# A change to a kernel

A Trainium2 kernel in raw Bass. Each change is traced through the code before it is run; then its result is given, and at the end why.

## The inputs

From the reference program:

~~~python
kernel_name = 'mk_gnn_preln_d2_gnn_r32_9a7814'
~~~

The reference program's inputs, by name, type and shape:

~~~text
x: float32 [50000, 128]
src: int32 [25000]
dst: int32 [25000]
edge_attr_128: float32 [25000, 128]
L0_gnn_W: float32 [128, 128]
L0_gnn_b: float32 [128]
L0_gnn_eps: float32 [1]
L1_gnn_u: float32 [16, 128]
L1_gnn_W1: float32 [128, 512]
L1_gnn_b1: float32 [128]
L1_gnn_W2: float32 [128, 384]
L1_gnn_b2: float32 [128]
~~~

## The kernel

This version passes the check below. Parts that the changes do not touch are left out, as marked.

~~~python
from contextlib import ExitStack
import concourse.bass as bass
from concourse import mybir
ALU = mybir.AluOpType
ACT = mybir.ActivationFunctionType
AX = mybir.AxisListType
F32 = mybir.dt.float32
I32 = mybir.dt.int32
P = 128
ROWS = 4
BATCH = P * ROWS
PAIR = 2 * P
UNROLL = 4
BAND_BELOW = 2
BAND_ABOVE = 2
LN_EPS = 1e-5
class Plan:
    def __init__(self, count, dense0=None, edge0=None):
        self.count, self.dense0, self.edge0 = count, dense0, edge0
        ends = [b + count for b in (dense0, edge0) if b is not None]
        self.steps = max(ends)
    def has_dense(self, s):
        return self.dense0 is not None and self.dense0 <= s < self.dense0 + self.count
    def has_edge(self, s):
        return self.edge0 is not None and self.edge0 <= s < self.edge0 + self.count
    def pattern(self, tick, reach):
        near = []
        for s in range(tick - reach, tick + reach + 1):
            near.append((self.has_dense(s), self.has_edge(s),
                         self.dense0 is not None and s == self.dense0 + self.count - 1,
                         self.edge0 is not None and s == self.edge0 + self.count - 1))
        return near
class Step:
    def __init__(self, plan, turn, slot, known):
        self.plan, self.turn, self.slot, self.known = plan, turn, slot, known
    def at(self, offset):
        s = self.slot + offset
        return Step(self.plan, self.turn + s // UNROLL, s % UNROLL, self.known + offset)
    @property
    def number(self):
        return self.turn * UNROLL + self.slot
    @property
    def dense(self):
        return self.plan.has_dense(self.known)
    @property
    def edge(self):
        return self.plan.has_edge(self.known)
    @property
    def batch(self):
        return self.number - self.plan.dense0
    @property
    def pair(self):
        return self.number - self.plan.edge0
    @property
    def last_batch(self):
        return self.known == self.plan.dense0 + self.plan.count - 1
    @property
    def last_pair(self):
        return self.known == self.plan.edge0 + self.plan.count - 1
def count_before(step, start, per=1):
    return (step.number - start) * per
def uses_of_slot(step, start):
    first = start + (step.known - start) % UNROLL
    return (step.number - first) // UNROLL + 1 if isinstance(step.turn, int) else \
        step.turn + (step.slot - first) // UNROLL + 1
def run_steps(eng, plan, body, reach=5):
    tick, end = -reach, plan.steps + reach
    while tick < end:
        run = tick
        while run < end and plan.pattern(run, reach) == plan.pattern(tick, reach):
            run += 1
        start = tick + (-tick) % UNROLL
        turns = max(0, (run - start) // UNROLL)
        if turns >= 2 and tick >= 0:
            for s in range(tick, start):
                body(Step(plan, s // UNROLL, s % UNROLL, s))
            with eng.Fori(start // UNROLL, start // UNROLL + turns) as turn:
                for slot in range(UNROLL):
                    body(Step(plan, turn, slot, start + slot))
            tick = start + UNROLL * turns
        else:
            body(Step(plan, tick // UNROLL, tick % UNROLL, tick))
            tick += 1
def gnn_kernel(nc, x, src, dst, edge_attr, W0, b0, eps, u, W1, b1, W2, b2, out):
    N, D = x.shape
    E = src.shape[0]
    assert D == P
    n_batch = -(-N // BATCH)
    n_pair = -(-E // PAIR)
# ... lines 90 to 94 left out
    tail_edges = E - (n_pair - 1) * PAIR
    assert P < tail_edges < PAIR
    pad_edges = n_pair * PAIR - E
    x1_dram = nc.dram_tensor("x1_scratch", (N + 2 * P, D), F32, kind="Internal").ap()
    agg_dram = nc.dram_tensor("agg_scratch", (N + 2 * P, D), F32, kind="Internal").ap()
    dst_dram = nc.dram_tensor("dst_padded", (n_pair * PAIR,), I32, kind="Internal").ap()
    src_dram = nc.dram_tensor("src_padded", (n_pair * PAIR,), I32, kind="Internal").ap()
    with ExitStack() as ctx:
        def sb(name, shape, dt=F32):
            return ctx.enter_context(nc.sbuf_tensor(name, shape, dt))
        def sem(name):
            return ctx.enter_context(nc.semaphore(name))
        ident = sb("ident", [P, P])
# ... lines 108 to 116 left out
        dst_f = sb("dst_f", [P, n_pair, 2])
        to_dump = sb("to_dump", [P, n_pair, 2])
        index = sb("index", [P, n_pair, 6], I32)
        same = sb("same", [P, n_pair, 3 * P])
        fast = sb("fast", [1, 1], I32)
        X = sb("X", [P, UNROLL, 8, P])
        H = sb("H", [P, 2, 8, P])
        stats = sb("stats", [P, 2, 8, 6])
        total = sb("total", [P, 2, 8])
# ... lines 126 to 145 left out
        bank = [ctx.enter_context(nc.psum_tensor(f"bank{i}", [P, 4, P], F32)) for i in range(8)]
# ... lines 147 to 153 left out
        brow = H[0:1, 1, 0:2, :]
        pad_dst = sb("pad_dst", [1, pad_edges], I32)
        pad_src = sb("pad_src", [1, pad_edges], I32)
        dump_i = sb("dump_i", [P, 2], I32)
        dump_f = sb("dump_f", [P, 2])
        base_i = sb("base_i", [P, 1], I32)
        base_f = sb("base_f", [P, 1])
        bound = sb("bound", [P, 4])
        ok = sb("ok", [P, 1])
        ones_col = sb("ones_col", [P, 1])
        zero_row = H[:, 0, 1, :]
        with ExitStack() as setup:
            def ssem(name):
                return ctx.enter_context(nc.semaphore(name))
# ... lines 168 to 172 left out
            dump_zeroed = ssem("dump_zeroed")
            consts = ssem("consts")
            dve_consts = ssem("dve_consts")
            pairs_f = ssem("pairs_f")
            turned = ssem("turned")
            w_ready = ssem("w_ready")
            biased = ssem("biased")
            chain = ssem("chain")
            counted = ssem("counted")
            block = setup.enter_context(nc.Block())
            @block.sync
            def _(sp):
                sp.dma_start(w1_in[:, :, :], W1.rearrange("o (c k) -> o c k", c=4)).then_inc(weights_in, 16)
                sp.dma_start(w2_in[:, 0:3, :], W2.rearrange("o (c k) -> o c k", c=3)).then_inc(weights_in, 16)
                sp.dma_start(w0_edge[:, :], W0).then_inc(weights_in, 16)
                with nc.allow_non_contiguous_dma(reason="one vector, a number to a partition"):
                    sp.dma_start(u_col[:, :], u[0:1, :].rearrange("a d -> d a")).then_inc(weights_in, 16)
                sp.dma_start(eps_col[:, :], eps.rearrange("(a d) -> a d", a=1).partition_broadcast(P)).then_inc(weights_in, 16)
                for r in range(ROWS):
                    sp.dma_start(b0_row[:, r, :], b0.rearrange("(a d) -> a d", a=1)).then_inc(rows_in, 16)
                sp.dma_start(brow[:, 0, :], b1.rearrange("(a d) -> a d", a=1)).then_inc(rows_in, 16)
                sp.dma_start(brow[:, 1, :], b2.rearrange("(a d) -> a d", a=1)).then_inc(rows_in, 16)
                sp.dma_start(dst_dram[0:E], dst).then_inc(padded, 16)
                sp.dma_start(src_dram[0:E], src).then_inc(padded, 16)
                sp.wait_ge(pads_ready, 2)
                sp.dma_start(dst_dram[E:n_pair * PAIR], pad_dst[0:1, :]).then_inc(padded, 16)
                sp.dma_start(src_dram[E:n_pair * PAIR], pad_src[0:1, :]).then_inc(padded, 16)
                sp.wait_ge(padded, 64)
                for t, of in enumerate((src_dram, dst_dram)):
                    sp.dma_start(pair_i[t], of.rearrange("(q h e) -> q h e", h=2, e=P)).then_inc(pairs_in, 16)
                sp.wait_ge(dve_consts, 4)
                for h in range(2):
                    sp.dma_start(x1_dram[N + h * P:N + (h + 1) * P, :], zero_row).then_inc(dump_zeroed, 16)
                for h in range(2):
                    sp.dma_start(agg_dram[N + h * P:N + (h + 1) * P, :], zero_row).then_inc(dump_zeroed, 16)
                sp.wait_ge(dump_zeroed, 64)
            @block.gpsimd
            def _(pool):
                nc.gpsimd.iota(pad_dst[:, :], pattern=[[1, pad_edges]], base=N + 2 * P - pad_edges,
                               channel_multiplier=0).then_inc(pads_ready, 1)
                nc.gpsimd.memset(pad_src[:, :], 0).then_inc(pads_ready, 1)
                nc.gpsimd.iota(dump_i[:, :], pattern=[[P, 2]], base=N, channel_multiplier=1).then_inc(consts, 1)
                nc.gpsimd.iota(base_i[:, :], pattern=[[0, 1]], base=0, channel_multiplier=BATCH).then_inc(consts, 1)
                pool.wait_ge(dve_consts, 2)
                nc.gpsimd.affine_select(out=ident[:, :], in_=ident[:, :], compare_op=ALU.not_equal, fill=1.0,
                                        base=0, pattern=[[-1, P]], channel_multiplier=1).then_inc(consts, 1)
                nc.gpsimd.affine_select(out=later[:, :], in_=later[:, :], compare_op=ALU.is_gt, fill=0.0,
                                        base=0, pattern=[[1, PAIR]], channel_multiplier=-1).then_inc(consts, 1)
            @block.tensor
            def _(pe):
                pe.wait_ge(consts, 4)
                pe.wait_ge(weights_in, 80)
                for c in range(4):
                    nc.tensor.transpose(bank[0][:, c, :], w1_in[:, c, :], ident[:, :])
                for c in range(3):
                    last = nc.tensor.transpose(bank[1][:, c, :], w2_in[:, c, :], ident[:, :])
                last.then_inc(turned, 1)
                pe.wait_ge(pairs_f, 2)
                for t in range(2):
                    for h in range(2):
                        last = nc.tensor.transpose(bank[2][:, 2 * t + h, 0:n_pair], pair_f[t][:, h, :],
                                                   ident[0:n_pair, 0:n_pair])
                last.then_inc(turned, 1)
                pe.wait_ge(w_ready, 3)
                pe.wait_ge(rows_in, 16 * (ROWS + 2))
                pe.wait_ge(dve_consts, 5)
                for c, wu in enumerate((w1T[:, 3, :], w2T[:, 2, :])):
                    nc.tensor.matmul(bank[3][:, c, :], u_wide, wu, start=True, stop=False)
                    last = nc.tensor.matmul(bank[3][:, c, :], ones_row[:, :], brow[:, c, :], start=False, stop=True)
                last.then_inc(biased, 1)
                pe.wait_ge(chain, 6)
                nc.tensor.matmul(bank[4][0:1, 0, 0:1], ok[0:n_pair, :], ones_col[0:n_pair, :],
                                 start=True, stop=True).then_inc(counted, 1)
            @block.vector
            def _(dve):
                nc.vector.memset(ident[:, :], 0.0).then_inc(dve_consts, 1)
                nc.vector.memset(later[:, :], 1.0).then_inc(dve_consts, 1)
                nc.vector.memset(ones_col[:, :], 1.0).then_inc(dve_consts, 1)
                nc.vector.memset(zero_row, 0.0).then_inc(dve_consts, 1)
                nc.vector.memset(ones_row[:, :], 1.0).then_inc(dve_consts, 1)
                nc.vector.memset(eps_ln[:, :], LN_EPS).then_inc(dve_consts, 1)
                dve.wait_ge(pairs_in, 32)
                for t in range(2):
                    nc.vector.tensor_copy(pair_f[t], pair_i[t]).then_inc(pairs_f, 1)
                dve.wait_ge(consts, 4)
                nc.vector.tensor_copy(dump_f[:, :], dump_i[:, :]).then_inc(chain, 1)
                nc.vector.tensor_copy(base_f[:, :], base_i[:, :]).then_inc(chain, 1)
                dve.wait_ge(pairs_f, 2)
                nc.vector.tensor_reduce(bound[0:n_pair, 0:1], pair_f[1], AX.XY, ALU.max).then_inc(chain, 1)
                nc.vector.tensor_reduce(bound[0:n_pair, 1:2], pair_f[1], AX.XY, ALU.min).then_inc(chain, 1)
                dve.wait_ge(chain, 4)
                nc.vector.tensor_scalar(bound[0:n_pair, 2:3], bound[0:n_pair, 0:1], base_f[0:n_pair, :],
                                        float((BAND_ABOVE + 1) * BATCH), ALU.subtract, ALU.is_lt).then_inc(chain, 1)
                dve.wait_ge(chain, 5)
                nc.vector.tensor_scalar(bound[0:n_pair, 3:4], bound[0:n_pair, 1:2], base_f[0:n_pair, :],
                                        float(-BAND_BELOW * BATCH), ALU.subtract, ALU.is_ge).then_inc(w_ready, 1)
                dve.wait_ge(w_ready, 1)
                nc.vector.tensor_tensor(ok[0:n_pair, :], bound[0:n_pair, 2:3], bound[0:n_pair, 3:4],
                                        ALU.mult).then_inc(chain, 1)
                dve.wait_ge(weights_in, 80)
                nc.vector.tensor_scalar(u_wide, zero_row, u_col[:, :], None, ALU.add).then_inc(w_ready, 1)
                nc.vector.tensor_scalar(eps_col[:, :], eps_col[:, :], 1.0, None, ALU.add).then_inc(chain, 1)
                dve.wait_ge(turned, 1)
                nc.vector.tensor_copy(w1T[:, :, :], bank[0][:, :, :])
                nc.vector.tensor_copy(w2T[:, :, :], bank[1][:, 0:3, :]).then_inc(w_ready, 1)
                dve.wait_ge(chain, 7)
                nc.vector.tensor_scalar(w0_node[:, :], w0_edge[:, :], eps_col[:, :], None, ALU.mult)
                dve.wait_ge(turned, 2)
                for t in range(2):
                    for h in range(2):
                        nc.vector.tensor_copy(index[:, :, 2 * t + h], bank[2][:, 2 * t + h, 0:n_pair])
                for h in range(2):
                    last = nc.vector.tensor_copy(dst_f[:, :, h], bank[2][:, 2 + h, 0:n_pair])
                last.then_inc(chain, 1)
                dve.wait_ge(chain, 8)
                for h in range(2):
                    nc.vector.tensor_scalar(to_dump[:, :, h], dst_f[:, :, h], -1.0, dump_f[:, h:h + 1],
                                            ALU.mult, ALU.add)
                dve.wait_ge(biased, 1)
                for r in range(2):
                    nc.vector.tensor_copy(c1_row[:, r, :], bank[3][0:1, 0, :])
                for r in range(ROWS):
                    nc.vector.tensor_copy(c2_fill[:, r, :], bank[3][:, 1, :])
                dve.wait_ge(counted, 1)
                nc.vector.tensor_scalar(fast[:, :], bank[4][0:1, 0, 0:1], float(n_pair) - 0.5, None,
                                        ALU.is_ge).then_inc(chain, 1)
                dve.wait_ge(chain, 9)
        def node_rows(table, step):
            if step.last_batch:
                rows = table[N - tail_nodes:N, :].rearrange("(p r) d -> p r d", r=tail_rows)
                return rows, tail_parts, tail_rows
            rows = table[bass.ds(step.batch * BATCH, BATCH), :].rearrange("(p r) d -> p r d", r=ROWS)
            return rows, P, ROWS
        def normalised(step, second):
            lo = 0 if step.dense else 4
            hi = (8 if second else 6) if step.edge else 4
            return lo, hi
        semaphores = {}
        def layer_phase(name, second, fast_plan, slow_plan, fill=False):
            with ExitStack() as scope:
                def psem(what, of=None):
                    key = f"{of or layer}_{what}"
                    if key not in semaphores:
                        semaphores[key] = ctx.enter_context(nc.semaphore(key))
                    return semaphores[key]
# ... lines 318 to 321 left out
                agg_loaded = [psem(f"agg_loaded{i}") for i in range(2)]
                stored = [psem(f"stored{i}") for i in range(2)]
                filled = psem("filled")
                scattered = psem("scattered")
                staged = psem("staged")
                placed = psem("placed")
                same_ready = psem("same_ready")
# ... lines 329 to 350 left out
                n_src = 4 if second else 2
                gather_from = x1_dram if second else x
                scatter_to = agg_dram if second else x1_dram
                def both_plans(eng, program):
                    flag = eng.value_load(fast[0:1, 0:1])
                    if slow_plan is None or fast_plan is None:
                        with eng.If(flag != 0 if slow_plan is None else flag == 0):
                            program(slow_plan or fast_plan)
                    else:
                        with eng.If(flag != 0):
                            program(fast_plan)
                        with eng.Else():
                            program(slow_plan)
                block = scope.enter_context(nc.Block())
                @block.sync
                def _(sp):
                    def program(plan):
                        d0, e0 = plan.dense0, plan.edge0
                        def tick(now):
                            ahead = now.at(3)
                            if ahead.dense:
                                if now.at(-1).dense:
                                    sp.wait_ge(node_out_ready, count_before(now, d0))
                                rows, parts, r = node_rows(x1_dram if second else x, ahead)
                                sp.dma_start(X[0:parts, ahead.slot, 0:r, :], rows).then_inc(x_in[ahead.slot], 16)
                            ahead = now.at(2)
                            if ahead.edge and second:
                                if now.at(-2).edge:
                                    sp.wait_ge(edge_flipped, count_before(now.at(-1), e0))
                                if ahead.last_pair:
                                    first = (n_pair - 1) * PAIR
                                    sp.dma_start(attr[:, ahead.slot, 0, :], edge_attr[first:first + P, :])\
                                      .then_inc(side_in[ahead.slot], 16)
                                    sp.dma_start(attr[0:tail_edges - P, ahead.slot, 1, :],
                                                 edge_attr[first + P:E, :]).then_inc(side_in[ahead.slot], 16)
                                else:
                                    rows = edge_attr[bass.ds(ahead.pair * PAIR, PAIR), :]
                                    sp.dma_start(attr[:, ahead.slot, :, :], rows.rearrange("(h e) d -> e h d", h=2))\
                                      .then_inc(side_in[ahead.slot], 16)
                            if ahead.edge and not second:
                                if now.at(-2).edge:
                                    sp.wait_ge(same_ready, count_before(now.at(-1), e0))
                                row = dst_dram[bass.ds(ahead.pair * PAIR, PAIR)].rearrange("(a e) -> a e", a=1)
                                sp.dma_start(dst_row[:, ahead.slot, :], row.partition_broadcast(P))\
                                  .then_inc(side_in[ahead.slot], 16)
                            if now.dense and not second:
                                rows, parts, r = node_rows(agg_dram, now)
                                sp.dma_start(rows, c2_fill[0:parts, 0:r, :]).then_inc(filled, 16)
                            done = now.at(-1)
                            if done.dense:
                                sp.wait_ge(node_out_ready, count_before(now, d0))
                                rows, parts, r = node_rows(out if second else x1_dram, done)
                                sp.dma_start(rows, node_out[0:parts, done.slot % 2, 0:r, :])\
                                  .then_inc(stored[done.slot % 2], 16)
                            if now.dense and second:
                                if e0 is not None:
                                    last_pair = now.at(BAND_ABOVE - d0 + e0)
                                    sp.wait_ge(scattered, count_before(last_pair.at(1), e0, 32) if last_pair.edge
                                               else 32 * n_pair)
                                if now.at(-2).dense:
                                    sp.wait_ge(z_link, count_before(now.at(-1), d0))
                                rows, parts, r = node_rows(agg_dram, now)
                                sp.dma_start(agg_in[0:parts, now.slot % 2, 0:r, :], rows)\
                                  .then_inc(agg_loaded[now.slot % 2], 16)
                        run_steps(sp, plan, tick)
                        if d0 is not None:
                            for s in range(2):
                                sp.wait_ge(stored[s], 16 * len(range(s, n_batch, 2)))
                            if not second:
                                sp.wait_ge(filled, 16 * n_batch)
                    both_plans(sp, program)
                @block.gpsimd
                def _(pool):
                    def program(plan):
                        d0, e0 = plan.dense0, plan.edge0
                        if e0 is None:
                            return
                        def tick(now):
                            done = now.at(-3 if second else -2)
                            if done.edge:
                                pool.wait_ge(edge_out_ready, count_before(done.at(1), e0))
                                pool.wait_ge(placed, count_before(done.at(1), e0))
                                if done.at(-1).edge:
                                    pool.wait_ge(scattered, count_before(done, e0, 32))
                                if d0 is not None and not second:
                                    reach = e0 - BAND_ABOVE
                                    whole = done.at(-reach)
                                    if whole.dense:
                                        pool.wait_ge(stored[whole.slot % 2], slot2_uses(whole, d0) * 16)
                                        pool.wait_ge(stored[1 - whole.slot % 2], slot2_uses(whole.at(-1), d0) * 16)
                                    else:
                                        for s in range(2):
                                            pool.wait_ge(stored[s], 16 * len(range(s, n_batch, 2)))
                                pool.sem_inc(pool_passed, 1)
                                for h in range(2):
                                    nc.gpsimd.indirect_dma_start(
                                        out=scatter_to[:, :],
                                        out_offset=bass.IndirectOffsetOnAxis(
                                            ap=scatter_at[:, done.slot, h:h + 1], axis=0),
                                        in_=edge_out[:, done.slot % 2, h, :], in_offset=None,
                                        compute_op=ALU.add).then_inc(scattered, 16)
                            ahead = now.at(3)
                            if ahead.edge:
                                pool.wait_ge(staged, count_before(ahead.at(1), e0))
                                if now.at(-1).edge:
                                    pool.wait_ge(h_ready, count_before(now, 0))
                                pool.sem_inc(pool_passed, 1)
                                for c in range(n_src):
                                    nc.gpsimd.indirect_dma_start(
                                        out=X[:, ahead.slot, 4 + c, :], out_offset=None,
                                        in_=gather_from[:, :],
                                        in_offset=bass.IndirectOffsetOnAxis(
                                            ap=gather_at[:, ahead.slot, c:c + 1], axis=0))\
                                        .then_inc(edge_in[ahead.slot], 16)
                        run_steps(pool, plan, tick)
                        pool.wait_ge(scattered, 32 * n_pair)
                    both_plans(pool, program)
                @block.vector
                def _(dve):
                    def program(plan):
                        d0, e0 = plan.dense0, plan.edge0
                        def tick(now):
# ... lines 473 to 482 left out
                            if done.dense and second:
                                dve.wait_ge(agg_loaded[w], slot2_uses(done, d0) * 16)
                                nc.vector.tensor_tensor(node_out[:, w, :, :], bank[6][:, :, :], agg_in[:, w, :, :],
                                                        ALU.add).then_inc(z_link, 1)
                                dve.wait_ge(z_link, count_before(now, d0))
                                nc.vector.scalar_tensor_tensor(out=node_out[:, w, :, :], in0=node_out[:, w, :, :],
# ... lines 489 to 492 left out
                            if older.edge and second:
                                dve.wait_ge(projected, count_before(now.at(-1), e0))
                                if now.at(-4).edge:
                                    dve.wait_ge(scattered, count_before(now.at(-3), e0, 32))
                                nc.vector.tensor_copy(edge_out[:, older.slot % 2, :, :], bank[4][:, 0:2, :])\
                                    .then_inc(edge_out_ready, 1)
                            if done.edge and second:
                                if now.at(-5).edge:
                                    dve.wait_ge(scattered, count_before(now.at(-4), e0, 32))
                                nc.vector.tensor_copy(scatter_at[:, done.slot, :],
                                                      index[:, bass.ds(done.pair, 1), 4:6]
                                                      .rearrange("p a c -> p (a c)")).then_inc(placed, 1)
# ... lines 505 to 548 left out
                            if has_far:
                                dve.wait_ge(stat_link, count_before(far, 0, 3) + 2)
                                nc.vector.scalar_tensor_tensor(out=gap[:, q, lo:hi], in0=gap[:, q, lo:hi],
                                                               scalar=P / 4.0, in1=gap[:, q, lo:hi],
                                                               op0=ALU.mult, op1=ALU.mult).then_inc(stat_link, 1)
                            if compare:
                                nc.vector.tensor_tensor_reduce(masked[:, PAIR:PAIR + P], eq[:, PAIR:], later[:, 0:P],
                                                               1.0, 0.0, ALU.mult, ALU.add, n_later[:, v, 1:2])\
                                    .then_inc(idx_link, 1)
                            if has_far:
                                dve.wait_ge(stat_link, count_before(far.at(1), 0, 3))
                                nc.vector.tensor_tensor(spread[:, q, lo:hi], spread[:, q, lo:hi],
                                                        gap[:, q, lo:hi], ALU.add).then_inc(mv_ready, 1)
                            if compare:
                                dve.wait_ge(idx_link, count_before(near, e0, 3) + 1)
# ... lines 564 to 568 left out
                                nc.vector.reciprocal(rstd[:, q, lo:hi], sd[:, q, lo:hi]).then_inc(rstd_link, 1)
                            if compare:
                                if now.at(-3).edge:
                                    dve.wait_ge(scattered, count_before(now.at(-2), e0, 32))
                                dve.wait_ge(idx_link, count_before(near, e0, 3) + 2)
                                nc.vector.tensor_tensor(scatter_at[:, near.slot, :], moved[:, :], mine, ALU.add)\
                                    .then_inc(placed, 1)
                                nc.vector.tensor_tensor(row, moved[:, :], mine, ALU.add).then_inc(idx_link, 1)
                            if has_far:
                                dve.wait_ge(rstd_link, count_before(far.at(1), 0))
                                nc.vector.scalar_tensor_tensor(out=nmr[:, q, lo:hi], in0=total[:, q, lo:hi],
                                                               scalar=-0.5, in1=rstd[:, q, lo:hi],
                                                               op0=ALU.mult, op1=ALU.mult).then_inc(coef_ready, 1)
                        run_steps(dve, plan, tick)
                    both_plans(dve, program)
                @block.scalar
                def _(act):
                    def program(plan):
                        d0, e0 = plan.dense0, plan.edge0
                        def tick(now):
                            nxt, later_step = now.at(1), now.at(2)
                            w = now.slot % 2
                            def deviation():
                                lo, hi = normalised(later_step, second)
                                r = later_step.slot % 2
                                act.wait_ge(mv_ready, count_before(now.at(3), 0))
                                nc.scalar.activation(sd[:, r, lo:hi], spread[:, r, lo:hi], ACT.Sqrt,
                                                     bias=eps_ln[:, :], scale=1.0 / P).then_inc(sd_ready, 1)
# ... lines 597 to 612 left out
                            def copy_hT():
                                act.wait_ge(flipped, count_before(now.at(1), d0))
                                if now.at(-1).dense:
                                    act.wait_ge(node_made, count_before(now, d0))
                                nc.scalar.copy(hT[:, :, :], bank[w if not second else 5][:, :, :])\
                                    .then_inc(hT_ready, 1)
                            def copy_sumT(of):
                                act.wait_ge(summed, count_before(of.at(1), e0))
                                if of.at(-1).edge:
                                    act.wait_ge(projected, count_before(of, e0))
                                nc.scalar.copy(sumT[:, :, :], bank[3 if second else 2][:, 0:2, :])\
                                    .then_inc(sumT_ready, 1)
                            done = now.at(-1)
                            if not second:
# ... lines 627 to 634 left out
                                if done.edge:
                                    act.wait_ge(projected, count_before(now, e0))
                                    if now.at(-3).edge:
                                        act.wait_ge(scattered, count_before(now.at(-2), e0, 32))
                                    nc.scalar.copy(edge_out[:, done.slot % 2, :, :], bank[3][:, 0:2, :])\
                                        .then_inc(edge_out_ready, 1)
                                if now.edge:
                                    act.wait_ge(same_ready, count_before(now.at(1), e0))
                                    nc.scalar.copy(same[:, bass.ds(now.pair, 1), :].rearrange("p a c -> p (a c)"),
                                                   equal[:, w, :]).then_inc(same_kept, 1)
                                return
                            normalise(0, 3)
                            if now.edge:
                                act.wait_ge(edge_flipped, count_before(now.at(1), e0))
                                if now.at(-1).edge:
                                    act.wait_ge(msg_made, count_before(now, e0))
                                nc.scalar.copy(eT[:, 0:4, :], bank[0][:, :, :])
                                nc.scalar.copy(eT[:, 4:6, :], bank[1][:, 0:2, :]).then_inc(eT_ready, 1)
# ... lines 653 to 674 left out
                            def flip_dense():
                                if now.at(-1).dense:
                                    pe.wait_ge(hT_ready, count_before(now, d0))
                                for r in range(ROWS):
                                    last = nc.tensor.transpose(bank[5 if second else w][:, r, :],
                                                               H[:, w, r, :], ident[:, :])
                                last.then_inc(flipped, 1)
                            def sums(of, lhs, to):
                                if of.at(-1).edge:
                                    pe.wait_ge(sumT_ready, count_before(of, e0))
                                eq = (same[:, bass.ds(of.pair, 1), :].rearrange("p a c -> p (a c)") if second
                                      else equal[:, w, :])
                                nc.tensor.matmul(to[:, 0:2, :].rearrange("p a c -> p (a c)"), lhs[0],
                                                 eq[:, 0:PAIR], start=True, stop=False)
                                nc.tensor.matmul(to[:, 1, :], lhs[1], eq[:, PAIR:], start=False, stop=True)\
                                    .then_inc(summed, 1)
                            def project(of, weight, to):
                                pe.wait_ge(sumT_ready, count_before(of.at(1), e0))
                                if of.at(-1).edge:
                                    pe.wait_ge(edge_out_ready, count_before(of, e0))
                                for h in range(2):
                                    last = nc.tensor.matmul(to[:, h, :], sumT[:, h, :], weight, start=True, stop=True)
                                last.then_inc(projected, 1)
# ... lines 698 to 761 left out
        def slot2_uses(step, start):
            return uses_in_two(step, start)
# ... lines 764 to 768 left out
def uses_in_two(step, start):
    per_turn = UNROLL // 2
    first = start + (step.known - start) % 2
    if isinstance(step.turn, int):
        return (step.number - first) // 2 + 1
    return step.turn * per_turn + (step.slot - first) // 2 + 1
_INS = ['x', 'src', 'dst', 'edge_attr_128', 'L0_gnn_W', 'L0_gnn_b', 'L0_gnn_eps', 'L1_gnn_u',
        'L1_gnn_W1', 'L1_gnn_b1', 'L1_gnn_W2', 'L1_gnn_b2']
def kernel(**inputs):
# ... lines 778 to 783 left out
    for name in _INS:
        a = _np.ascontiguousarray(inputs[name])
        arrays[f"in_{name}_dram"] = a
        args.append(nc.dram_tensor(f"in_{name}_dram", a.shape, _mybir.dt.from_np(a.dtype), kind="ExternalInput").ap())
    x = inputs['x']
    out = nc.dram_tensor("out_0_dram", x.shape, _mybir.dt.from_np(_np.dtype('float32')), kind="ExternalOutput").ap()
# ... lines 790 to 793 left out
~~~

## The check

Each version is built for the chip and then run in the instruction-level simulator with its race detector on. The run must end, and the outputs must be finite and agree with the reference within bounds. A version can fail by a data race, a semaphore race, a deadlock, NaN or inf, wrong values, a read of memory that it has not written, or a refusal by the build. The simulator fills memory that was never written with NaN and refuses most reads of bytes that still belong to an earlier tile.

## Change 1, to the kernel above

~~~diff
--- before.py
+++ after.py
@@ -63,7 +63,7 @@
     first = start + (step.known - start) % UNROLL
     return (step.number - first) // UNROLL + 1 if isinstance(step.turn, int) else \
         step.turn + (step.slot - first) // UNROLL + 1
-def run_steps(eng, plan, body, reach=5):
+def run_steps(eng, plan, body, reach=7):
     tick, end = -reach, plan.steps + reach
     while tick < end:
         run = tick
@@ -95,8 +95,10 @@
     tail_edges = E - (n_pair - 1) * PAIR
     assert P < tail_edges < PAIR
     pad_edges = n_pair * PAIR - E
-    x1_dram = nc.dram_tensor("x1_scratch", (N + 2 * P, D), F32, kind="Internal").ap()
-    agg_dram = nc.dram_tensor("agg_scratch", (N + 2 * P, D), F32, kind="Internal").ap()
+    DUMPS = 4
+    assert n_pair % 2 == 0
+    x1_dram = nc.dram_tensor("x1_scratch", (N + DUMPS * P, D), F32, kind="Internal").ap()
+    agg_dram = nc.dram_tensor("agg_scratch", (N + DUMPS * P, D), F32, kind="Internal").ap()
     dst_dram = nc.dram_tensor("dst_padded", (n_pair * PAIR,), I32, kind="Internal").ap()
     src_dram = nc.dram_tensor("src_padded", (n_pair * PAIR,), I32, kind="Internal").ap()
     with ExitStack() as ctx:
@@ -119,6 +121,7 @@
         index = sb("index", [P, n_pair, 6], I32)
         same = sb("same", [P, n_pair, 3 * P])
         fast = sb("fast", [1, 1], I32)
+        landed = sb("landed", [1, n_pair], I32)
         X = sb("X", [P, UNROLL, 8, P])
         H = sb("H", [P, 2, 8, P])
         stats = sb("stats", [P, 2, 8, 6])
@@ -154,10 +157,14 @@
         brow = H[0:1, 1, 0:2, :]
         pad_dst = sb("pad_dst", [1, pad_edges], I32)
         pad_src = sb("pad_src", [1, pad_edges], I32)
-        dump_i = sb("dump_i", [P, 2], I32)
-        dump_f = sb("dump_f", [P, 2])
+        dump_i = sb("dump_i", [P, DUMPS], I32)
+        dump_f = sb("dump_f", [P, DUMPS])
         base_i = sb("base_i", [P, 1], I32)
         base_f = sb("base_f", [P, 1])
+        least_f = H[0:1, 1, 2, 0:n_pair]
+        overlap = H[0:1, 1, 3, 0:n_pair]
+        extreme = H[0:1, 1, 4:6, 0:n_pair]
+        least_i = H[0:1, 1, 6, 0:n_pair].bitcast(I32)
         bound = sb("bound", [P, 4])
         ok = sb("ok", [P, 1])
         ones_col = sb("ones_col", [P, 1])
@@ -179,6 +186,7 @@
             biased = ssem("biased")
             chain = ssem("chain")
             counted = ssem("counted")
+            table_link = ssem("table_link")
             block = setup.enter_context(nc.Block())
             @block.sync
             def _(sp):
@@ -201,18 +209,21 @@
                 for t, of in enumerate((src_dram, dst_dram)):
                     sp.dma_start(pair_i[t], of.rearrange("(q h e) -> q h e", h=2, e=P)).then_inc(pairs_in, 16)
                 sp.wait_ge(dve_consts, 4)
-                for h in range(2):
+                for h in range(DUMPS):
                     sp.dma_start(x1_dram[N + h * P:N + (h + 1) * P, :], zero_row).then_inc(dump_zeroed, 16)
-                for h in range(2):
+                for h in range(DUMPS):
                     sp.dma_start(agg_dram[N + h * P:N + (h + 1) * P, :], zero_row).then_inc(dump_zeroed, 16)
-                sp.wait_ge(dump_zeroed, 64)
+                sp.wait_ge(dump_zeroed, 2 * DUMPS * 16)
             @block.gpsimd
             def _(pool):
-                nc.gpsimd.iota(pad_dst[:, :], pattern=[[1, pad_edges]], base=N + 2 * P - pad_edges,
+                nc.gpsimd.iota(pad_dst[:, :], pattern=[[1, pad_edges]], base=N + DUMPS * P - pad_edges,
                                channel_multiplier=0).then_inc(pads_ready, 1)
                 nc.gpsimd.memset(pad_src[:, :], 0).then_inc(pads_ready, 1)
-                nc.gpsimd.iota(dump_i[:, :], pattern=[[P, 2]], base=N, channel_multiplier=1).then_inc(consts, 1)
+                nc.gpsimd.iota(dump_i[:, :], pattern=[[P, DUMPS]], base=N, channel_multiplier=1).then_inc(consts, 1)
                 nc.gpsimd.iota(base_i[:, :], pattern=[[0, 1]], base=0, channel_multiplier=BATCH).then_inc(consts, 1)
+                nc.gpsimd.iota(least_i[:, 0::2], pattern=[[32, n_pair // 2]], base=-32, channel_multiplier=0)
+                nc.gpsimd.iota(least_i[:, 1::2], pattern=[[32, n_pair // 2]], base=0,
+                               channel_multiplier=0).then_inc(consts, 1)
                 pool.wait_ge(dve_consts, 2)
                 nc.gpsimd.affine_select(out=ident[:, :], in_=ident[:, :], compare_op=ALU.not_equal, fill=1.0,
                                         base=0, pattern=[[-1, P]], channel_multiplier=1).then_inc(consts, 1)
@@ -220,7 +231,7 @@
                                         base=0, pattern=[[1, PAIR]], channel_multiplier=-1).then_inc(consts, 1)
             @block.tensor
             def _(pe):
-                pe.wait_ge(consts, 4)
+                pe.wait_ge(consts, 5)
                 pe.wait_ge(weights_in, 80)
                 for c in range(4):
                     nc.tensor.transpose(bank[0][:, c, :], w1_in[:, c, :], ident[:, :])
@@ -233,6 +244,11 @@
                         last = nc.tensor.transpose(bank[2][:, 2 * t + h, 0:n_pair], pair_f[t][:, h, :],
                                                    ident[0:n_pair, 0:n_pair])
                 last.then_inc(turned, 1)
+                pe.wait_ge(chain, 4)
+                for m in range(2):
+                    last = nc.tensor.transpose(bank[4][0:1, 1 + m, 0:n_pair], bound[0:n_pair, m:m + 1],
+                                               ident[0:n_pair, 0:n_pair])
+                last.then_inc(turned, 1)
                 pe.wait_ge(w_ready, 3)
                 pe.wait_ge(rows_in, 16 * (ROWS + 2))
                 pe.wait_ge(dve_consts, 5)
@@ -241,7 +257,7 @@
                     last = nc.tensor.matmul(bank[3][:, c, :], ones_row[:, :], brow[:, c, :], start=False, stop=True)
                 last.then_inc(biased, 1)
                 pe.wait_ge(chain, 6)
-                nc.tensor.matmul(bank[4][0:1, 0, 0:1], ok[0:n_pair, :], ones_col[0:n_pair, :],
+                nc.tensor.matmul(bank[5][0:1, 0, 0:1], ok[0:n_pair, :], ones_col[0:n_pair, :],
                                  start=True, stop=True).then_inc(counted, 1)
             @block.vector
             def _(dve):
@@ -254,7 +270,7 @@
                 dve.wait_ge(pairs_in, 32)
                 for t in range(2):
                     nc.vector.tensor_copy(pair_f[t], pair_i[t]).then_inc(pairs_f, 1)
-                dve.wait_ge(consts, 4)
+                dve.wait_ge(consts, 5)
                 nc.vector.tensor_copy(dump_f[:, :], dump_i[:, :]).then_inc(chain, 1)
                 nc.vector.tensor_copy(base_f[:, :], base_i[:, :]).then_inc(chain, 1)
                 dve.wait_ge(pairs_f, 2)
@@ -285,16 +301,25 @@
                     last = nc.vector.tensor_copy(dst_f[:, :, h], bank[2][:, 2 + h, 0:n_pair])
                 last.then_inc(chain, 1)
                 dve.wait_ge(chain, 8)
-                for h in range(2):
-                    nc.vector.tensor_scalar(to_dump[:, :, h], dst_f[:, :, h], -1.0, dump_f[:, h:h + 1],
-                                            ALU.mult, ALU.add)
+                for d in range(DUMPS):
+                    of = (slice(None), slice(d // 2, None, 2), d % 2)
+                    nc.vector.tensor_scalar(to_dump[of], dst_f[of], -1.0, dump_f[:, d:d + 1], ALU.mult, ALU.add)
+                dve.wait_ge(turned, 3)
+                nc.vector.tensor_copy(extreme, bank[4][0:1, 1:3, 0:n_pair]).then_inc(table_link, 1)
+                nc.vector.tensor_copy(least_f, least_i).then_inc(table_link, 1)
+                dve.wait_ge(table_link, 2)
+                nc.vector.tensor_tensor(overlap[:, 1:], extreme[:, 1, 1:], extreme[:, 0, 0:n_pair - 1],
+                                        ALU.is_le).then_inc(table_link, 1)
+                dve.wait_ge(table_link, 3)
+                nc.vector.scalar_tensor_tensor(out=landed[:, 1:], in0=overlap[:, 1:], scalar=32.0, in1=least_f[:, 1:],
+                                               op0=ALU.mult, op1=ALU.add)
                 dve.wait_ge(biased, 1)
                 for r in range(2):
                     nc.vector.tensor_copy(c1_row[:, r, :], bank[3][0:1, 0, :])
                 for r in range(ROWS):
                     nc.vector.tensor_copy(c2_fill[:, r, :], bank[3][:, 1, :])
                 dve.wait_ge(counted, 1)
-                nc.vector.tensor_scalar(fast[:, :], bank[4][0:1, 0, 0:1], float(n_pair) - 0.5, None,
+                nc.vector.tensor_scalar(fast[:, :], bank[5][0:1, 0, 0:1], float(n_pair) - 0.5, None,
                                         ALU.is_ge).then_inc(chain, 1)
                 dve.wait_ge(chain, 9)
         def node_rows(table, step):
@@ -322,7 +347,7 @@
                 agg_loaded = [psem(f"agg_loaded{i}") for i in range(2)]
                 stored = [psem(f"stored{i}") for i in range(2)]
                 filled = psem("filled")
-                scattered = psem("scattered")
+                scattered = [psem(f"scattered{i}") for i in range(2)]
                 staged = psem("staged")
                 placed = psem("placed")
                 same_ready = psem("same_ready")
@@ -351,6 +376,11 @@
                 n_src = 4 if second else 2
                 gather_from = x1_dram if second else x
                 scatter_to = agg_dram if second else x1_dram
+                def wait_scattered(eng, step, e0):
+                    eng.wait_ge(scattered[(step.known - e0) % 2], uses_in_two(step, e0) * 32)
+                def wait_all_scattered(eng):
+                    for parity in range(2):
+                        eng.wait_ge(scattered[parity], 32 * (n_pair // 2))
                 def both_plans(eng, program):
                     flag = eng.value_load(fast[0:1, 0:1])
                     if slow_plan is None or fast_plan is None:
@@ -405,8 +435,12 @@
                             if now.dense and second:
                                 if e0 is not None:
                                     last_pair = now.at(BAND_ABOVE - d0 + e0)
-                                    sp.wait_ge(scattered, count_before(last_pair.at(1), e0, 32) if last_pair.edge
-                                               else 32 * n_pair)
+                                    if last_pair.edge:
+                                        if last_pair.at(-1).edge:
+                                            wait_scattered(sp, last_pair.at(-1), e0)
+                                        wait_scattered(sp, last_pair, e0)
+                                    else:
+                                        wait_all_scattered(sp)
                                 if now.at(-2).dense:
                                     sp.wait_ge(z_link, count_before(now.at(-1), d0))
                                 rows, parts, r = node_rows(agg_dram, now)
@@ -430,8 +464,14 @@
                             if done.edge:
                                 pool.wait_ge(edge_out_ready, count_before(done.at(1), e0))
                                 pool.wait_ge(placed, count_before(done.at(1), e0))
-                                if done.at(-1).edge:
-                                    pool.wait_ge(scattered, count_before(done, e0, 32))
+                                if done.at(-2).edge:
+                                    wait_scattered(pool, done.at(-2), e0)
+                                if done.at(-4).edge:
+                                    pool.wait_ge(scattered[(done.known - e0 + 1) % 2],
+                                                 pool.value_load(landed[0:1, bass.ds(done.pair, 1)],
+                                                                 min_val=32, max_val=32 * n_pair))
+                                elif done.at(-1).edge:
+                                    wait_scattered(pool, done.at(-1), e0)
                                 if d0 is not None and not second:
                                     reach = e0 - BAND_ABOVE
                                     whole = done.at(-reach)
@@ -448,7 +488,7 @@
                                         out_offset=bass.IndirectOffsetOnAxis(
                                             ap=scatter_at[:, done.slot, h:h + 1], axis=0),
                                         in_=edge_out[:, done.slot % 2, h, :], in_offset=None,
-                                        compute_op=ALU.add).then_inc(scattered, 16)
+                                        compute_op=ALU.add).then_inc(scattered[(done.known - e0) % 2], 16)
                             ahead = now.at(3)
                             if ahead.edge:
                                 pool.wait_ge(staged, count_before(ahead.at(1), e0))
@@ -463,7 +503,7 @@
                                             ap=gather_at[:, ahead.slot, c:c + 1], axis=0))\
                                         .then_inc(edge_in[ahead.slot], 16)
                         run_steps(pool, plan, tick)
-                        pool.wait_ge(scattered, 32 * n_pair)
+                        wait_all_scattered(pool)
                     both_plans(pool, program)
                 @block.vector
                 def _(dve):
@@ -493,12 +533,12 @@
                             if older.edge and second:
                                 dve.wait_ge(projected, count_before(now.at(-1), e0))
                                 if now.at(-4).edge:
-                                    dve.wait_ge(scattered, count_before(now.at(-3), e0, 32))
+                                    wait_scattered(dve, now.at(-3).at(-1), e0)
                                 nc.vector.tensor_copy(edge_out[:, older.slot % 2, :, :], bank[4][:, 0:2, :])\
                                     .then_inc(edge_out_ready, 1)
                             if done.edge and second:
                                 if now.at(-5).edge:
-                                    dve.wait_ge(scattered, count_before(now.at(-4), e0, 32))
+                                    wait_scattered(dve, now.at(-4).at(-1), e0)
                                 nc.vector.tensor_copy(scatter_at[:, done.slot, :],
                                                       index[:, bass.ds(done.pair, 1), 4:6]
                                                       .rearrange("p a c -> p (a c)")).then_inc(placed, 1)
@@ -569,7 +609,7 @@
                                 nc.vector.reciprocal(rstd[:, q, lo:hi], sd[:, q, lo:hi]).then_inc(rstd_link, 1)
                             if compare:
                                 if now.at(-3).edge:
-                                    dve.wait_ge(scattered, count_before(now.at(-2), e0, 32))
+                                    wait_scattered(dve, now.at(-2).at(-1), e0)
                                 dve.wait_ge(idx_link, count_before(near, e0, 3) + 2)
                                 nc.vector.tensor_tensor(scatter_at[:, near.slot, :], moved[:, :], mine, ALU.add)\
                                     .then_inc(placed, 1)
@@ -635,7 +675,7 @@
                                 if done.edge:
                                     act.wait_ge(projected, count_before(now, e0))
                                     if now.at(-3).edge:
-                                        act.wait_ge(scattered, count_before(now.at(-2), e0, 32))
+                                        wait_scattered(act, now.at(-2).at(-1), e0)
                                     nc.scalar.copy(edge_out[:, done.slot % 2, :, :], bank[3][:, 0:2, :])\
                                         .then_inc(edge_out_ready, 1)
                                 if now.edge:
~~~

### Trace

1. The diff, in order.
   - `run_steps` reach goes from 5 to 7.
   - `DUMPS = 4`, an even-`n_pair` assert, both scratch tables longer by 2P rows.
   - New `landed` [1, n_pair] I32.
   - `dump_i`/`dump_f` are [P, 4]. Views `least_f`, `overlap`, `extreme`, `least_i` lie in H[0:1, 1, 2..6].
   - New semaphore `table_link`. Zeroing loops run 4 times with a wait of 128.
   - Pool: `pad_dst` base moves, `dump_i` is wider, two iotas into `least_i`; `consts` ends at 5.
   - PE: waits `consts` 5, two transposes into bank[4], `turned` reaches 3, the count goes to bank[5].
   - DVE: `to_dump` by pair parity, then the table into `landed`, then `fast` from bank[5].
   - `scattered` becomes two semaphores by pair parity. The waits of SP, Pool, DVE and ACT and the Pool increment are rewritten.

2. Reach. The farthest new test is `done.at(-4).edge` with `done = now.at(-3)`, hence offset -7. With reach 7 a folded loop has one answer to that test in all its turns. Parity `(done.known - e0) % 2` is fixed per slot because UNROLL is 4.

3. Dump rows. `d = 0..3` takes pairs of parity `d // 2` and half `d % 2`, base `N + d*P`, from `pattern=[[P, DUMPS]]`. The four slices cover `to_dump` whole. With `n_pair` even the last pair is odd, so its half 1 uses d=3. Its pad at partition `P - pad_edges + i` has dst `N + 4P - pad_edges + i`, exactly N + 3P + p. The table has N + 4P rows, so nothing leaves it. Zeroing: 8 DMAs of 16 give 128, matching `2 * DUMPS * 16`.

4. The parity of `n_pair` can be computed from printed shapes: E = 25000 and `PAIR` = 256 give `n_pair` = 98, even. An odd value would stop the build at the assert. The assert holds here.

5. `consts` gets `dump_i` 1, `base_i` 2, second `least_i` iota 3, two affine_selects 5. DVE and PE wait for 5. The first `least_i` iota has no increment, but both write partition 0, served by one Q7 core, which takes instructions in sequence; the increment on the second follows it. Pool itself waits only for `dve_consts` 2, issued at the head of the DVE program, so no cycle forms.

6. PE. `pe.wait_ge(chain, 4)`: increments are `dump_f` 1, `base_f` 2, max 3, min 4, all DVE and in order. DVE reaches 4 before it waits for `turned`. The transposes read `bound[:, 0:1]` and `[:, 1:2]`; DVE later writes columns 2 and 3, separate bytes. The output is one partition by `n_pair` columns with a matching `ident` corner. `turned` 1, 2, 3 are matched by DVE waits 1, 2, 3. PE's later waits on `w_ready` 3 and `chain` 6 depend on DVE work before `turned` 2 only. No deadlock.

7. Could a bank be shared by two engines at once? DVE reads bank[4] after `turned` 3 while PE may already run the count. The count now writes bank[5], read after `counted`. Biases use bank[3], read after `biased`. The Trainium skill's PSUM page says two engines on one bank and quadrant collide; here each bank has a semaphore between its writer and reader.

8. Table arithmetic. `extreme[:, 0]` is the max, `extreme[:, 1]` the min. `overlap[j] = min[j] <= max[j-1]`; if false, every dst of j exceeds every dst of j-1, sorted or not. `least[2k] = 32k - 32`, `least[2k+1] = 32k`.
   - j=4 waits on parity 1: pair 1 done is 32, pair 3 done is 64. Table 32, or 64 when overlapping.
   - j=5 waits on parity 0: pairs 0 and 2 give 64, pair 4 gives 96. Table 64 or 96.
   - Last j = n_pair-1 = 2k+1: without overlap 32k, with overlap 32(k+1), the full parity total 32*(n_pair/2).
   So no value exceeds what has been issued. `min_val=32` holds from j=4. Element 0 of `landed` is never written, and `done.at(-4).edge` keeps reads at pair 4 and up. Values are small integers, exact in fp32.

9. `table_link`: two copies to 2, wait 2, compare to 3, wait 3, then the `landed` write. Same-engine reads thus have waits, as the skill's VectorE page demands. The `landed` write has no increment, but the later `fast` write carries `chain` 9 and DVE is strict FIFO; setup ends after `dve.wait_ge(chain, 9)`, before the Pool load in a later block. The bytes have a writer under that name.

10. H views. `brow` is row 1, planes 0 and 1; `zero_row` is row 0, plane 1; the new ones are planes 2 to 6. The homes of `u_wide`, `pair_i`, `pair_f`, `w1_in` are in left-out lines; no printed line shows an overlap.

11. Can different increments meet one `scattered` wait? Before scatter j, Pool waits `wait_scattered(pool, done.at(-2), e0)`, so one parity semaphore has only one pair, two DMAs of 16, in flight. Every threshold is a multiple of 32. `uses_in_two` for j=6 gives 4, hence 128, pairs 0, 2, 4, 6. In a loop `turn*2 + (slot-first)//2 + 1` agrees. The DMA page's warning about shared semaphores is met: a threshold names whole pairs.

12. Two accumulates on the same row? Pairs j and j-1 can overlap in flight only with disjoint ranges, and their dump rows differ by parity. j and j-2 are separated by the wait; j-3 was waited for before j-1. For j below 4, `elif done.at(-1).edge` waits in full.

13. Buffer reuse. DVE second layer: `older` = now-2, former user of `edge_out` is now-4, waited for by `now.at(-3).at(-1)`. `scatter_at` of done=now-1 was now-5, waited. First layer: near=now+1 was now-3, waited; ACT `edge_out` of now-1 was now-3, waited. None relies on the pair of the other parity.

14. SP `agg_in` load needs all pairs up to `last_pair`; it waits for `last_pair.at(-1)` and `last_pair`, both parities, else for all. `wait_all_scattered` sums to 32*n_pair at Pool's end.

15. `pool.wait_ge` with a loaded value: other waits already take loop expressions and `value_load` is used for `fast`. The number of registers the added loads take is not shown. The increments of `pool_passed` keep number and order.

16. Weighing. The riskiest new access is the overlapping accumulate of pair j beside pair j-1, closed by `ALU.is_le` on min and max, the parity dump rows and the `done.at(-2)` wait. The residue is hidden H aliasing and register use. No printed line leads to a failure, so the forecast is a pass.

Verdict before the run: it passes the check (chance of passing: 77 in 100).

### Result

The version passed the check.

## Why change 1 passed

A near version failed with a data race:

~~~text
PsumBankConflict: PSUM bank conflict (core 0): DVE READ(bank4) and the earlier PE WRITE(bank4) both use PSUM bank 4, partitions 0-31, and nothing orders them: the earlier instruction is PE instruction #18 and engine DVE is only synchronized with PE instructions through #13.
Prior Instruction I-121 :  PE Matmult wait:S[chain]>=6 out=[dt.float32@bank4_set:[[512, 1], [1, 1]]] in=[dt.float32@ones_col_set:[[1, 98], [1, 1]], dt.float32@ok_set:[[1, 98], [1, 1]]] start_tensor_calc=True stop_tensor_calc=True tile_size=(128, 32) tile_position=(0, 0)  update:S[counted]++1
[cut]
~~~

From that version to this one:

~~~diff
--- before.py
+++ after.py
@@ -258,5 +258,5 @@
                 last.then_inc(biased, 1)
                 pe.wait_ge(chain, 6)
-                nc.tensor.matmul(bank[4][0:1, 0, 0:1], ok[0:n_pair, :], ones_col[0:n_pair, :],
+                nc.tensor.matmul(bank[5][0:1, 0, 0:1], ok[0:n_pair, :], ones_col[0:n_pair, :],
                                  start=True, stop=True).then_inc(counted, 1)
             @block.vector
@@ -320,5 +320,5 @@
                     nc.vector.tensor_copy(c2_fill[:, r, :], bank[3][:, 1, :])
                 dve.wait_ge(counted, 1)
-                nc.vector.tensor_scalar(fast[:, :], bank[4][0:1, 0, 0:1], float(n_pair) - 0.5, None,
+                nc.vector.tensor_scalar(fast[:, :], bank[5][0:1, 0, 0:1], float(n_pair) - 0.5, None,
                                         ALU.is_ge).then_inc(chain, 1)
                 dve.wait_ge(chain, 9)
~~~

The easiest place to break was PSUM bank 4 in setup. PE transposes `bound` into `bank[4][0:1, 1 + m, 0:n_pair]`, and DVE copies `bank[4][0:1, 1:3, 0:n_pair]` into `extreme` after `dve.wait_ge(turned, 3)`. PE's next waits, `w_ready` 3 and `chain` 6, are met by DVE work placed before that copy. The count matmul can therefore run beside the copy.

This version writes the count to `bank[5][0:1, 0, 0:1]`, and DVE reads it after `dve.wait_ge(counted, 1)`. The near version wrote it to bank 4. Its message names I-121, PE #18, waiting for `chain` 6, against a DVE read of bank 4 synchronized only through #13. Counted from 1, the transposes are 4 + 3 + 4 + 2 = 13, and after four bias matmuls the count is #18. The read is thus the `extreme` copy: the only other DVE read of bank 4 in setup follows `counted`, which #18 itself sets.

The deciding rule comes from the message, and the Trainium skill's PSUM page agrees: two engines on one bank and quadrant need an order even at different columns. The old kernel was protected because bank 4's only DVE read in setup came after `counted`.

The overlapping scatters hold through the `done.at(-2)` wait, the `landed` threshold and dump rows split by pair parity.

The trace in hindsight. The forecast was right. Step 7 decided it: it asked whether PE could run the count during DVE's read and closed on bank 5. Steps 8, 11 and 12 close the scatter risk. The message's 98 partitions for `ok` agree with step 4: `n_pair` is 98, even, so the last threshold is 1536, or 1568 with overlap, and the two parity totals sum to 3136. The pass settles, for the simulator, the doubts on H aliasing and register use in steps 10 and 15. Step 13 rested on left-out definitions of `older`, the DVE `done` and `near`. Behaviour on the chip was not run.

To carry over. When a change adds a PSUM read by one engine in a bank and quadrant where another engine has a later write, check that this write waits for the new read, even if the columns differ, or goes to another bank or quadrant.
